# A change to a kernel

A Trainium2 kernel in raw Bass. Each change is traced through the code before it is run; then its result is given, and at the end why.

## The inputs

From the reference program:

~~~python
kernel_name = 'mk_flamingo_gated_d1_seqx_r8_79acd5'
~~~

The reference program's inputs, by name, type and shape:

~~~text
x: float32 [2, 512, 128]
ctx_1024: float32 [2, 154, 128]
g_xattn: float32 [1]
g_ffn: float32 [1]
L0_xattn_Wq: float32 [128, 128]
L0_xattn_Wk: float32 [128, 128]
L0_xattn_Wv: float32 [128, 128]
L0_xattn_Wo: float32 [128, 128]
L0_ffn_Wr: float32 [128, 8]
L0_ffn_W1: float32 [8, 128, 512]
L0_ffn_b1: float32 [8, 512]
L0_ffn_W2: float32 [8, 512, 128]
L0_ffn_b2: float32 [8, 128]
~~~

## The kernel

This version passes the check below. Parts that the changes do not touch are left out, as marked.

~~~python
from contextlib import ExitStack
import concourse.bass as bass
from concourse import mybir
F32 = mybir.dt.float32
F32R = mybir.dt.float32r
BF16 = mybir.dt.bfloat16
F16 = mybir.dt.float16
U32 = mybir.dt.uint32
ALU = mybir.AluOpType
ACT = mybir.ActivationFunctionType
AX = mybir.AxisListType
P = 128
B, S, D = 2, 512, 128
C = 154
H, HD = 16, 8
T = B * S
NT = T // P
QT = S // P
C1 = C - P
CP = P + 32
# ... lines 21 to 23 left out
TOPK = 2
CAP = max(1, int(T * 1.25 / E))
SLOTS = TOPK * CAP
ST = -(-SLOTS // P)
STORED = E - 2
# ... lines 29 to 31 left out
SCALE = float(HD) ** -0.5
# ... lines 33 to 35 left out
NG = 4 * B
VW = 32
ONES_AT = (2 * HD, HD + 1)
# ... lines 39 to 48 stand in the diff
            return stack.enter_context(nc.sbuf_tensor(name, shape, dt))
        def psum(name, shape, dt=F32):
            return stack.enter_context(nc.psum_tensor(name, shape, dt))
        def sem(name):
            return stack.enter_context(nc.semaphore(name))
        slots = nc.dram_tensor("slots", (PLACES, ROW), F32, kind="Internal").ap()
        results = nc.dram_tensor("results", (TOPK * T, D), F32, kind="Internal").ap()
        X = sb("X", [P, NT, D])
        CT = sb("CT", [P, B, P + 4 * 32])
        WQ, WK, WV, WO = (sb(n, [P, D]) for n in ("WQ", "WK", "WV", "WO"))
        WR = sb("WR", [P, E])
# ... lines 60 to 63 left out
        G = sb("G", [P, 2])
        zeros = sb("zeros", [P, D])
        slot0 = sb("slot0", [P, ROW])
        identf = sb("identf", [P, P])
# ... lines 68 to 73 stand in the diff
        pack_q = sb("pack_q", [P, 2, 4, 4, 4, HD], F32R)
        mask_q = sb("mask_q", [P, 4, P], BF16)
# ... lines 76 to 79 left out
        base = sb("base", [P, TOPK, E])
# ... lines 81 to 87 left out
        xn = xn_all[:, 0:NT * D].rearrange("p (n d) -> p n d", n=NT)
        xnT = xn_all[:, NT * D:2 * NT * D].rearrange("p (b q) -> p b q", b=B)
        q_all = sb("q_all", [P, 2 * B * S], F32R)
        qT = q_all[:, :].rearrange("p (w b q) -> p w b q", w=2, b=B)
# ... lines 92 to 98 stand in the diff
        w1_all = sb("w1_all", [P, E * 2 * F], F32R)
        k_pack = w1_all[:, SPLIT_FIRST * 2 * F:SPLIT_FIRST * 2 * F + 4 * B * CP].rearrange(
            "p (i b k) -> p i b k", i=4, b=B)
        k1 = shared[:, B * H * C:B * H * C + B * 4 * P].rearrange("p (b i j k) -> p b i j k", b=B, i=4, j=4)
        late = sb("late", [P, 2 * B * H * VW + 2 * S])
# ... lines 104 to 110 stand in the diff
        parts_all = sb("parts_all", [P, E * ST * ROW], F32R)
        pack_k_raw = q_pack_all[:, 0:2 * 4 * P].bitcast(F32).rearrange(
# ... lines 113 to 119 left out
        gate = sb("gate", [P, 2])
# ... lines 121 to 124 left out
        WOT = wo_wr[:, 0:D]
        WRC = wo_wr[:, D:D + E]
        WOR = sb("WOR", [P, E])
# ... lines 128 to 145 left out
        place_no = sb("place_no", [P, ON_CHIP, SLOTS])
        half_rows = ON_CHIP * QT * SLOTS
# ... lines 148 to 154 stand in the diff
        hT = late[:, 0:2 * FC * SLOTS].rearrange("p (t c s) -> p t c s", t=2, c=FC)
        hT_part = shared[:, 0:2 * 2 * FC * SLOTS].rearrange("p (t w c s) -> p t w c s", t=2, w=2, c=FC)
# ... lines 157 to 183 left out
        sc = psum("sc", [P, 4, 512])
        sc1 = psum("sc1", [P, 512])
        av = psum("av", [P, 512])
        turn = [psum(f"turn{n}", [P, 512]) for n in range(2)]
        x_in = [sem(f"x_in{b}") for b in range(B)]
        ctx_in, ctx_rep, wk_in, wv_in, wq_in, wo_in, small_in = (
            sem(n) for n in ("ctx_in", "ctx_rep", "wk_in", "wv_in", "wq_in", "wo_in", "small_in"))
# ... lines 191 to 193 left out
        consts1, consts2, consts3 = sem("consts1"), sem("consts2"), sem("consts3")
        laid = sem("laid")
        vec_step = sem("vec_step")
        var_ready, rstd_ready, xn_ready = sem("var_ready"), sem("rstd_ready"), sem("xn_ready")
        kv_ps, kT_ready, v_ready = (sem(n) for n in ("kv_ps", "kT_ready", "v_ready"))
        minus_ready, k_packed_ps, k_packed = sem("minus_ready"), sem("k_packed_ps"), sem("k_packed")
        q_packed_ps, q_packed = sem("q_packed_ps"), sem("q_packed")
        kT_split, kTr_first, kTr_ready, k_ready = sem("kT_split"), sem("kTr_first"), sem("kTr_ready"), sem("k_ready")
# ... lines 202 to 208 stand in the diff
        w_high, w_split, w_late_split = sem("w_high"), sem("w_split"), sem("w_late_split")
        upto_cleared = sem("upto_cleared")
        cleared, zeroed = sem("cleared"), sem("zeroed")
        gate_ready = sem("gate_ready")
# ... lines 213 to 224 left out
        back = [sem(f"back{n}") for n in range(2)]
# ... lines 226 to 234 left out
        blocks = ((0, QT), (QT, NT))
# ... lines 236 to 264 stand in the diff
            sp.dma_start(X[:, 0:QT, :], x_d[:, 0:QT, :]).then_inc(x_in[0], 16)
            sp.dma_start(CT[:, :, 0:C], ctxT[:, :, 0:C]).then_inc(ctx_in, 16)
            sp.dma_start(CT[:, :, C:CP], ctxT[:, :, 0:CP - C]).then_inc(ctx_in, 16)
            sp.dma_start(X[:, QT:NT, :], x_d[:, QT:NT, :]).then_inc(x_in[1], 16)
            sp.dma_start(WV[:, :], wvT).then_inc(wv_in, 16)
            sp.wait_ge(zero_ready, 1)
            sp.dma_start(slots.rearrange("(p n) r -> p n r", p=P),
                         slot0[:, :].unsqueeze(1).to_broadcast([P, PLACES // P, ROW])).then_inc(laid, 16)
# ... lines 273 to 307 left out
        def _(pool):
            steps = [0]
            def step(ins):
                steps[0] += 1
                ins.then_inc(pool_step, 1)
                pool.wait_ge(pool_step, steps[0])
# ... lines 314 to 318 left out
            step(pool.memset(head_mask[:, :, :], 1.0))
            step(pool.affine_select(out=identf[:, :], in_=identf[:, :], compare_op=ALU.not_equal, fill=1.0,
# ... lines 321 to 329 stand in the diff
                                    channel_multiplier=1))
            def packing(dst, part_of):
                for pair, part in enumerate(part_of):
                    m = dst[:, part, :, :, pair, :]
                    last = pool.affine_select(out=m, in_=m, compare_op=ALU.not_equal, fill=1.0, base=0,
                                              pattern=[[-HD, 4], [-32, 4], [-1, HD]], channel_multiplier=1)
                return last
            def root(tiles, n):
                pool.wait_ge(var_ready, n)
                nc.gpsimd.tensor_tensor(rstd[:, slice(*tiles)], mean_var[:, slice(*tiles), 1],
                                        half[:, slice(*tiles)], ALU.pow).then_inc(rstd_ready, 1)
            step(pool.memset(mask_q[:, :, :], 0.0))
            pool.affine_select(out=mask_q[:, :, :], in_=mask_q[:, :, :], compare_op=ALU.is_ge, fill=NEG,
# ... lines 343 to 389 stand in the diff
            pool.iota(expert_no[:, :], pattern=[[1, E]], base=0, channel_multiplier=0,
                      allow_small_or_imprecise_dtypes=True)
            pool.iota(base[:, :, :], pattern=[[CAP, TOPK], [SLOTS, E]], base=-1, channel_multiplier=0,
# ... lines 393 to 404 left out
            def split_weights(n):
                e = n // 2
                pool.wait_ge(w_in[e], 32)
                w, part = ((w1_whole(e), w1_part[:, e]), (w2_whole(e), w2_part(e)))[n % 2]
                step(pool.tensor_copy(part[:, 0], w))
# ... lines 410 to 420 stand in the diff
                pool.wait_ge(rows_ready, 1 if k == 0 else 2 + t - QT)
# ... lines 422 to 425 left out
                        bounds_check=E * SLOTS - 1, oob_is_err=False).then_inc(sent, 16)
# ... lines 427 to 433 stand in the diff
                if g == SPLIT_FIRST:
                    pool.wait_ge(pool_step, steps[0])
                    pool.iota(token_row, pattern=[[1, NT], [NT, P]], base=0, channel_multiplier=0,
# ... lines 437 to 456 left out
        def _(act):
            act.dma_start(WK[:, :], wkT).then_inc(wk_in, 16)
            act.dma_start(WQ[:, :], wqT).then_inc(wq_in, 16)
            def clear(dst, n):
# ... lines 461 to 467 stand in the diff
                act.wait_ge(xnT_ps, b + 1)
# ... lines 469 to 475 stand in the diff
            for i in range(4):
                act.wait_ge(k_packed_ps, i + 1)
                act.activation(k_pack[:, i], (sc1, av)[i % 2][:, 0:B * CP].rearrange("p (b k) -> p b k", b=B),
                               ACT.Identity, bias=minus_one[:, :]).then_inc(k_packed, 1)
            def place_values():
                act.wait_ge(kv_ps, 2)
                act.wait_ge(zeroed, 1)
                act.activation(v0[:, :, :, 0:HD],
                               av[:, 0:B * D].rearrange("p (b h d) -> p b h d", b=B, h=H),
                               ACT.Copy).then_inc(v_ready, 1)
                for j in range(4):
                    q = slice(32 * j, 32 * j + C1)
# ... lines 488 to 503 stand in the diff
                act.activation(w2_part(e)[:, 0], w2_whole(e), ACT.Copy).then_inc(w_high, 1)
# ... lines 505 to 511 stand in the diff
                act.wait_ge(diff_ready, k + 1)
                act.wait_ge(consts3, 2)
                act.activation(rows[:, tiles, D + 1], diff[:, tiles], ACT.Exp).then_inc(ediff_ready, 1)
            for g in range(NG):
# ... lines 516 to 530 stand in the diff
                    exp_of_difference(0)
            def normalised(tiles):
                act.wait_ge(shift_ready, 1)
                for t in range(*tiles):
                    act.activation(rows[:, t, 0:D], x1[:, t, :], ACT.Identity, bias=shift[:, t:t + 1],
                                   scale=rstd[:, t:t + 1]).then_inc(rows_ready, 1)
# ... lines 537 to 590 left out
            for h in range(2):
                act.wait_ge(sum_ps, h + 1)
# ... lines 593 to 610 stand in the diff
                              skip_group_check=True)
            def add_zeros(ps, n):
                for _ in range(n):
                    pe.matmul(ps.rearrange("p (n d) -> p n d", n=2), identb[:, :],
                              zeros[:, :].bitcast(BF16).unsqueeze(1).to_broadcast([P, 2, 2 * P]), start=False,
                              stop=False, skip_group_check=True)
            pe.wait_ge(zero_ready, 1)
            for n in (4, 4, 2):
                pe.matmul(sc[:, 3, 0:n * P].rearrange("p (n d) -> p n d", n=n), zeros[:, :],
                          zeros[:, :].unsqueeze(1).to_broadcast([P, n, P]), start=True, stop=True,
                          skip_group_check=True)
            pe.wait_ge(ctx_in, 32)
            pe.wait_ge(wk_in, 16)
            pe.matmul(sc1[:, 0:B * CP], WK[:, :], CT[:, :, 0:CP], start=True, stop=True).then_inc(kv_ps, 1)
# ... lines 625 to 632 stand in the diff
                for t in range(QT):
                    mm = pe.transpose(sc[:, b, t * P:t * P + P], xn[:, QT * b + t, :], identf[:, :])
                mm.then_inc(xnT_ps, 1)
# ... lines 636 to 642 stand in the diff
            pe.wait_ge(kT_split, 1)
            pe.wait_ge(pack_ready, 1)
            def pack_keys(i):
                if i >= 2:
                    pe.wait_ge(k_packed, i - 1)
                for part in range(2):
                    mm = pe.matmul((sc1, av)[i % 2][:, 0:B * CP],
                                   pack_k[:, part, i].rearrange("p j s d -> p (j s d)"),
                                   kT_part[:, part].rearrange("p b k -> p (b k)"), start=(part == 0),
# ... lines 652 to 673 stand in the diff
                              start=(part == 0), stop=False, skip_group_check=True)
# ... lines 675 to 688 stand in the diff
                                   skip_group_check=True)
                    if j % 2:
# ... lines 691 to 698 stand in the diff
                          skip_group_check=True).then_inc(sc_full, 1)
            def values(g):
                b, i = divmod(g, 4)
                if g and g % 2 == 0:
                    pe.wait_ge(oT_ready, g // 2)
                pe.wait_ge(sc_free, 3 * g + 3)
                pe.wait_ge(masked, g + 1)
                for j in range(4):
                    at = VW * (4 * j + i) - HD * (i % 2)
                    pe.matmul(av[32 * j:32 * j + VW, :],
                              v0[:, b].rearrange("p h d -> p (h d)")[:, at:at + VW], p0[:, g % 2, j, :],
                              start=(g % 2 == 0), stop=False, skip_group_check=True)
            def last_values(g):
                b, i = divmod(g, 4)
                at = 4 * VW * i - HD * (i % 2)
                pe.matmul(av[:, P:S], v1[:, b].rearrange("p i j d -> p (i j d)")[:, at:at + 4 * VW], p1[:, g % 2, :],
                          start=False, stop=True, skip_group_check=True).then_inc(pv_done, 1)
# ... lines 716 to 726 left out
                    pe.wait_ge(turn_free, use_of["fold", tiles[0] // QT * 2 + 1])
# ... lines 728 to 769 left out
            def router(part):
# ... lines 771 to 778 left out
                else:
                    pe.wait_ge(router_ready, 1)
                    for t in range(QT):
                        mm = pe.matmul(ps[:, t * E:t * E + E], xnT[:, part, t * P:t * P + P], WRC, start=(t == 0),
                                       stop=True, skip_group_check=True)
                    if part == 0:
                        mm = pe.matmul(ps[:, QT * E:QT * E + E], WOT, WRC, start=False, stop=True,
                                       skip_group_check=True)
# ... lines 787 to 796 stand in the diff
                pe.wait_ge(k_packed, 4)
                for b in range(B):
                    pe.matmul(av[:, b * D:b * D + D], CT[:, b, 0:P], WV[:, :], start=(b == 0), stop=True,
                              skip_group_check=True)
                for b in range(B):
                    mm = pe.matmul(av[:, (B + b) * D:(B + b) * D + D], CT[:, b, P:P + 128], WV[:, :],
                                   start=False, stop=True, skip_group_check=True)
                mm.then_inc(kv_ps, 1)
            pack_keys(0)
# ... lines 806 to 867 stand in the diff
                if g in ROUTER:
                    router(ROUTER[g])
            def gather_on_chip(e, k):
                ps = gathered(e)
                pe.wait_ge(sel_ready, 1 if k == 0 else e + 2)
                if k == 0:
                    pe.wait_ge(sc_free, 3 * NG)
                    pe.wait_ge(oT_ready, NG // 2)
# ... lines 876 to 969 left out
            def turn_sums(h):
# ... lines 971 to 974 left out
                mm.then_inc(sum_turned, 1)
# ... lines 976 to 982 left out
            for h in range(2):
# ... lines 984 to 990 stand in the diff
                dve.wait_ge(vec_step, steps[0])
# ... lines 992 to 1001 stand in the diff
                step(last)
                for t in range(*tiles):
                    last = dve.bn_aggr(mean_var[:, t, :], stats[:, t, :])
                step(last)
                v = mean_var[:, slice(*tiles), 1]
                dve.tensor_scalar(v, v, EPS, None, ALU.add).then_inc(var_ready, 1)
            def layernorm(tiles, src, dst, ready):
                norms[0] += 1
                dve.wait_ge(rstd_ready, norms[0])
                for t in range(*tiles):
                    last = dve.tensor_scalar(dst[:, t, 0:D], src[:, t, :], mean_var[:, t, 0:1],
                                             rstd[:, t:t + 1], ALU.subtract, ALU.mult)
# ... lines 1014 to 1023 stand in the diff
                dve.tensor_tensor(attn[:, :, pair % 2].rearrange("p t (j r d) -> p t j r d", j=4, r=2),
                                  ps[:, :, 0:2 * HD].rearrange("p (t j) (r d) -> p t j r d", t=QT, r=2),
                                  inv[:, pair].rearrange("p (t j) r -> p t j r", t=QT).unsqueeze(4)
                                  .to_broadcast([P, QT, 4, 2, HD]),
                                  ALU.mult).then_inc(turn_free, 1)
# ... lines 1029 to 1132 left out
            def place(k):
# ... lines 1134 to 1136 left out
                dve.tensor_tensor(picked[:, cols, :],
                                  ps[:, 0:(t1 - t0) * TOPK * E].rearrange("p (c e) -> p c e", e=E),
                                  onehot[:, t0:t1].rearrange("p t k e -> p (t k) e"),
                                  ALU.mult).then_inc(turn_free, 1)
                dve.wait_ge(turn_free, uses[0])
# ... lines 1142 to 1145 left out
                dve.tensor_tensor(slot_of[:, cols], first[:, cols], over[:, cols],
                                  ALU.add).then_inc(slot_ready, 1)
            dve.memset(pack_k_raw, 0.0)
# ... lines 1149 to 1157 stand in the diff
            step(dve.tensor_copy(kT_part[:, 0], kT[:, :, :]))
# ... lines 1159 to 1176 stand in the diff
                if n == 1:
                    choose(k)
                if n == 2:
                    residual(k)
# ... lines 1181 to 1198 stand in the diff
                if g == NG - 2:
                    layernorm(blocks[0], x1, rows, rows_ready)
# ... lines 1201 to 1203 left out
                if g == 1:
                    dve.wait_ge(rstd_ready, 2)
                    dve.tensor_tensor(std[:, :], mean_var[:, :, 1], rstd[:, :], ALU.mult)
                    dve.tensor_scalar(centre[:, :], identf[:, :], -1.0 / D, None, ALU.add).then_inc(centre_ready, 1)
# ... lines 1208 to 1322 left out
            for c in range(NPIECES):
# ... lines 1324 to 1326 left out
                dve.tensor_tensor(fin[:, tiles, :], fin[:, tiles, :], sc[:, h, at * P:(at + n) * P].rearrange(
                    "p (n d) -> p n d", n=n), ALU.add).then_inc(fin_ready, 1)
def kernel(x, ctx_1024, g_xattn, g_ffn, L0_xattn_Wq, L0_xattn_Wk, L0_xattn_Wv, L0_xattn_Wo,
# ... lines 1330 to 1334 left out
    arrays = {
        "x": np.reshape(x, (T, D)),
        "ctxT": np.transpose(ctx_1024, (2, 0, 1)),
        "gx": g_xattn,
        "gf": g_ffn,
        "wqT": np.transpose(L0_xattn_Wq),
        "wkT": np.transpose(L0_xattn_Wk),
        "wvT": np.transpose(L0_xattn_Wv),
        "woT": woT,
        "wr": L0_ffn_Wr,
        "w1": L0_ffn_W1,
        "b1T": np.transpose(np.reshape(L0_ffn_b1, (E, FC, P)), (2, 0, 1)),
# ... lines 1347 to 1351 left out
    for name, a in arrays.items():
        arrays[name] = a = np.ascontiguousarray(a)
        args.append(nc.dram_tensor(name, a.shape, mybir.dt.from_np(a.dtype), kind="ExternalInput").ap())
# ... lines 1355 to 1358 left out
~~~

## The check

Each version is built for the chip and then run in the instruction-level simulator with its race detector on. The run must end, and the outputs must be finite and agree with the reference within bounds. A version can fail by a data race, a semaphore race, a deadlock, NaN or inf, wrong values, a read of memory that it has not written, or a refusal by the build. The simulator fills memory that was never written with NaN and refuses most reads of bytes that still belong to an earlier tile.

## Change 1, to the kernel above

~~~diff
--- before.py
+++ after.py
@@ -39,10 +39,12 @@
 SPLIT_FIRST = 4
 ON_CHIP = 2
 PRODUCTS = ((0, 0), (0, 1), (1, 0))
-def groups_of_heads(qt):
+HALF = P // 2
+HH = H // 2
+def pieces_of_half(b, qt):
     if qt == 0:
-        return [(4 * n, 4, P) for n in range(4)]
-    return [(0, 3, C), (3, 3, C), (6, 3, C), (9, 3, C), (12, 2, C), (14, 2, C)]
+        return [((0, 2), (2, 4), (6, 2)), ((0, 4), (4, 4), None)][b]
+    return [((0, 2), (2, 3), (5, 3)), ((0, 3), (3, 3), (6, 2))][b]
 def build(nc, x, ctxT, gx, gf, wqT, wkT, wvT, woT, wr, w1, b1T, w2, b2T, out):
     with ExitStack() as stack:
         def sb(name, shape, dt=F32):
@@ -68,6 +70,7 @@
         identb = sb("identb", [P, P], BF16)
         identr = sb("identr", [P, P], F32R)
         head_mask = sb("head_mask", [P, 4, 4])
+        half_mask = sb("half_mask", [P, 4, 2])
         block_mask = sb("block_mask", [P, 4])
         minus_raw = sb("minus_raw", [P, 4, 2])
         minus_one = sb("minus_one", [P, 1])
@@ -92,7 +95,7 @@
         kT = sb("kT", [P, B, CP])
         kT_part = sb("kT_part", [P, 2, B, CP], F32R)
         shared = sb("shared", [P, B * H * C + B * 4 * P], F32R)
-        kTr = shared[:, 0:B * H * C].rearrange("p (b h k) -> p b h k", b=B, h=H)
+        kTr = shared[:, 0:B * HH * C].rearrange("p (b h k) -> p b h k", b=B, h=HH)
         q_pack_all = sb("q_pack_all", [P, 4 * B * S], F32R)
         q_pack = q_pack_all[:, :].rearrange("p (i b q) -> p i b q", i=4, b=B)
         pack_k = q_pack_all[:, 0:2 * 4 * P].rearrange("p (w i j s d) -> p w i j s d", w=2, i=4, j=4, s=4)
@@ -104,7 +107,7 @@
         v_all = late[:, 0:2 * B * H * VW]
         v0 = v_all[:, 0:B * H * VW].rearrange("p (b h d) -> p b h d", b=B, h=H)
         v1 = v_all[:, B * H * VW:2 * B * H * VW].rearrange("p (b i j d) -> p b i j d", b=B, i=4, j=4)
-        top = sb("top", [P, QT, H, 4 * HD], F32R)
+        top = sb("top", [P, QT, 2, HH, 4 * HD], F32R)
         p0_all = sb("p0_all", [P, 2 * 4 * S])
         p0 = p0_all[:, :].rearrange("p (t j q) -> p t j q", t=2, j=4)
         p1 = sb("p1", [P, 2, Q1])
@@ -148,7 +151,7 @@
         sel_first = parts_all[:, 0:half_rows].rearrange("p (e t s) -> p e t s", e=ON_CHIP, t=QT)
         sel_last = shared[:, 0:2 * 2 * FC * SLOTS].rearrange("p (e x) -> p e x", e=ON_CHIP)[
             :, :, 0:QT * SLOTS].rearrange("p e (t s) -> p e t s", t=QT)
-        rows_part = top[:, :, :, :].rearrange("p t h d -> p (t h d)").rearrange("p (w t d) -> p w t d", w=2, t=NT)
+        rows_part = top[:, :, :, :, :].rearrange("p t a h d -> p (t a h d)").rearrange("p (w t d) -> p w t d", w=2, t=NT)
         def sel(e, t):
             return sel_first[:, e, t, :] if t < QT else sel_last[:, e, t - QT, :]
         xsT = q_all[:, 0:2 * 2 * SLOTS].rearrange("p (t w s) -> p t w s", t=2, w=2)
@@ -202,7 +205,7 @@
         xnT_ps, xnT_ready, q_ps, q_high, q_ready = (
             sem(n) for n in ("xnT_ps", "xnT_ready", "q_ps", "q_high", "q_ready"))
         turn_full, turn_free = sem("turn_full"), sem("turn_free")
-        pack_ready = sem("pack_ready")
+        pack_ready, ones_laid = sem("pack_ready"), sem("ones_laid")
         sc_full, sc_free, pv_done = sem("sc_full"), sem("sc_free"), sem("pv_done")
         masked = sem("masked")
         oT_ready = sem("oT_ready")
@@ -236,29 +239,19 @@
         HALVES = ((QT, QT + 2), (QT + 2, NT))
         BESIDE = [(5, 0, 0), (6, 0, 2)]
         BEHIND = [(5, 0, 1), (6, 0, 3)]
-        ROUTER = {2: "weights", 3: 0, 5: 1}
-        maxima_todo = [(b, qt, *h) for b in range(B) for i in range(4) for qt in range(QT)
-                       for h in groups_of_heads(qt) if h[0] // 4 == i]
-        shares = (7, 8, 6, 6, 6, 5, 5, 1)
-        maxima_first = maxima_todo[:shares[0]]
-        FIRST_HEADS = 6
-        def maxima_beside(g, n):
-            todo = maxima_todo[sum(shares[:g + 1]):sum(shares[:g + 2])]
-            cut = (0, 1, 2, 3, 4, 5, None) if g else (0, 1, 2, 4, 5, 6, None)
-            return todo[cut[n]:cut[n + 1]]
+        ROUTER = {2: "weights", 3: 0, 4: 1}
         FOLD = (3, 5, 7, 9)
-        turns = shares[0] * ["maximum"] + [("pack", 0)]
-        for g in range(NG + 2):
-            turns += ["maximum" for n in (0, 1) for _ in maxima_beside(g, n)]
-            turns += [("fold", FOLD.index(g))] if g in FOLD else []
-            turns += ["maximum" for _ in maxima_beside(g, 2)]
-            turns += ["after" for when, _, _ in BESIDE if when == g]
-            turns += [("pack", g + 1)] if g + 1 < NG else []
-            turns += ["maximum" for n in (3, 4, 5) for _ in maxima_beside(g, n)]
-            turns += ["after" for when, _, _ in BEHIND if when == g]
-            turns += ["router"] if g in ROUTER else []
-        def fold_use(pair):
-            return sum(t[0] != "pack" for t in turns[:turns.index(("fold", pair)) + 1])
+        FIRST_HEADS = 2
+        maxima_todo = [(b, qt, *pieces_of_half(b, qt)[n], P if qt == 0 else C)
+                       for b in range(B) for n in range(3) for qt in range(QT) if pieces_of_half(b, qt)[n]]
+        maxima_first = maxima_todo[:4]
+        shares = ((1, 1, 1, 1, 0), (1, 1, 1, 1, 0), (1, 1, 0, 0, 1), (0, 1, 1, 0, 1), (1, 1, 1, 0, 1), (0, 1, 0, 0, 0))
+        def maxima_at(g, n):
+            if g >= len(shares):
+                return []
+            before = len(maxima_first) + sum(sum(x) for x in shares[:g]) + sum(shares[g][:n])
+            return maxima_todo[before:before + shares[g][n]]
+        homes = []
         block = stack.enter_context(nc.Block())
         @block.sync
         def _(sp):
@@ -321,9 +314,10 @@
                                     base=0, pattern=[[-1, P]], channel_multiplier=1))
             step(pool.affine_select(out=head_mask[:, :, :], in_=head_mask[:, :, :], compare_op=ALU.is_ge,
                                     fill=0.0, base=0, pattern=[[-HD, 4], [-32, 4]], channel_multiplier=1))
-            pool.affine_select(out=head_mask[:, :, :], in_=head_mask[:, :, :], compare_op=ALU.is_ge,
-                               fill=0.0, base=HD - 1, pattern=[[HD, 4], [32, 4]],
-                               channel_multiplier=-1).then_inc(consts1, 1)
+            step(pool.affine_select(out=head_mask[:, :, :], in_=head_mask[:, :, :], compare_op=ALU.is_ge,
+                                    fill=0.0, base=HD - 1, pattern=[[HD, 4], [32, 4]], channel_multiplier=-1))
+            pool.tensor_tensor(half_mask[:, :, :], head_mask[:, :, 0:2], head_mask[:, :, 2:4],
+                               ALU.add).then_inc(consts1, 1)
             step(pool.memset(minus_raw[:, :, :], 0.0))
             step(pool.affine_select(out=minus_raw[:, :, :], in_=minus_raw[:, :, :], compare_op=ALU.not_equal,
                                     fill=-1.0, base=-3 * HD, pattern=[[-32, 4], [-1, 2]],
@@ -343,47 +337,58 @@
                                base=0, pattern=[[0, 4], [-1, P]], channel_multiplier=1)
             pool.tensor_copy(identr[:, :], identf[:, :])
             pool.tensor_copy(identb[:, :], identf[:, :]).then_inc(consts2, 1)
-            root((0, QT), 1)
-            root((QT, NT), 2)
-            pool.wait_ge(cleared, 1)
-            packing(pack_k, [kp for kp, qp in PRODUCTS]).then_inc(pack_ready, 1)
-            packing(pack_q, [qp for kp, qp in PRODUCTS]).then_inc(pack_ready, 1)
-            pool.wait_ge(ctx_in, 32)
-            for b in range(B):
-                pool.tensor_copy(CT[:, b, CP:P + 4 * 32].rearrange("p (j k) -> p j k", k=32),
-                                 CT[:, b, P:CP].unsqueeze(1).to_broadcast([P, 3, 32])).then_inc(ctx_rep, 1)
-            def keys_for_max(b, h0):
-                pool.tensor_tensor(kTr[:, b, h0:H],
-                                   kT_part[:, 0, b, 0:C].unsqueeze(1).to_broadcast([P, H - h0, C]),
-                                   head_mask[:, :, :].rearrange("p i j -> p (i j)")[:, h0:H].unsqueeze(2)
-                                   .to_broadcast([P, H - h0, C]), ALU.mult).then_inc(kTr_ready, 1)
-            pool.wait_ge(kT_split, 1)
-            keys_for_max(0, FIRST_HEADS)
-            pool.wait_ge(zeroed, 1)
-            for r in range(2):
-                c = ONES_AT[r]
-                step(pool.memset(v0[:, :, :, :].rearrange("p b (n r) d -> p b n r d", r=2)[:, :, :, r, c:c + 1], 1.0))
-                for j in range(4):
-                    step(pool.memset(v1[32 * j:32 * j + C1, :, :, j, :].rearrange(
-                        "p b (n r) d -> p b n r d", r=2)[:, :, :, r, c:c + 1], 1.0))
             step(pool.memset(block_mask[:, :], 1.0))
             step(pool.affine_select(out=block_mask[:, :], in_=block_mask[:, :], compare_op=ALU.is_ge,
                                     fill=0.0, base=0, pattern=[[-32, 4]], channel_multiplier=1))
             step(pool.affine_select(out=block_mask[:, :], in_=block_mask[:, :], compare_op=ALU.is_ge,
                                     fill=0.0, base=31, pattern=[[32, 4]], channel_multiplier=-1))
+            root((0, QT), 1)
+            pool.wait_ge(cleared, 1)
+            packing(pack_k, [kp for kp, qp in PRODUCTS]).then_inc(pack_ready, 1)
+            root((QT, NT), 2)
+            packing(pack_q, [qp for kp, qp in PRODUCTS]).then_inc(pack_ready, 1)
+            def keys_for_max(b, h0):
+                pool.tensor_tensor(kTr[:, b, h0:HH],
+                                   kT_part[:, 0, b, 0:C].unsqueeze(1).to_broadcast([P, HH - h0, C]),
+                                   half_mask[:, :, :].rearrange("p i j -> p (i j)")[:, h0:HH].unsqueeze(2)
+                                   .to_broadcast([P, HH - h0, C]), ALU.mult).then_inc(kTr_ready, 1)
+            pool.wait_ge(ctx_in, 32)
+            for b in range(B):
+                pool.tensor_copy(CT[:, b, CP:P + 4 * 32].rearrange("p (j k) -> p j k", k=32),
+                                 CT[:, b, P:CP].unsqueeze(1).to_broadcast([P, 3, 32])).then_inc(ctx_rep, 1)
+            pool.wait_ge(kT_split, 1)
+            keys_for_max(0, FIRST_HEADS)
             step(pool.memset(mask_k1[:, :], 0.0))
             for j in range(4):
                 m = mask_k1[32 * j:32 * j + 32, :]
                 step(pool.affine_select(out=m, in_=m, compare_op=ALU.is_ge, fill=NEG, base=0,
                                         pattern=[[1, 32]], channel_multiplier=-1))
             pool.memset(ones[:, :], 1.0).then_inc(consts3, 1)
-            pool.wait_ge(k_packed, 4)
-            for b in range(B):
+            def last_keys_of(b):
                 pool.tensor_tensor(k1[:, b], k_pack[:, :, b, P:CP].unsqueeze(2).to_broadcast([P, 4, 4, 32]),
                                    block_mask[:, :].unsqueeze(1).unsqueeze(3).to_broadcast([P, 4, 4, 32]),
                                    ALU.mult).then_inc(k_ready, 1)
+            pool.wait_ge(k_packed, 4)
+            last_keys_of(0)
+            pool.wait_ge(zeroed, 1)
+            for r in range(2):
+                c = ONES_AT[r]
+                step(pool.memset(v0[:, :, :, :].rearrange("p b (n r) d -> p b n r d", r=2)[:, :, :, r, c:c + 1], 1.0))
+                for j in range(4):
+                    last = pool.memset(v1[32 * j:32 * j + C1, :, :, j, :].rearrange(
+                        "p b (n r) d -> p b n r d", r=2)[:, :, :, r, c:c + 1], 1.0)
+                    if r == 0 or j < 3:
+                        step(last)
+            last.then_inc(ones_laid, 1)
+            keys_for_max(1, 0)
+            def later_keys(g):
+                pool.wait_ge(sc_free, 3 * g + 3)
+                m = p0[:, g % 2, :, 0:P]
+                pool.affine_select(out=m, in_=m, compare_op=ALU.is_ge, fill=0.0, base=0,
+                                   pattern=[[0, 4], [1, P]], channel_multiplier=-1).then_inc(masked, 1)
+            later_keys(0)
             pool.memset(upto[:, :], 1.0).then_inc(upto_cleared, 1)
-            keys_for_max(1, 0)
+            last_keys_of(1)
             pool.wait_ge(upto_cleared, 1)
             pool.affine_select(out=upto[:, :], in_=upto[:, :], compare_op=ALU.is_ge, fill=0.0,
                                base=0, pattern=[[1, P]], channel_multiplier=-1)
@@ -410,11 +415,6 @@
                 last = pool.tensor_tensor(part[:, 1], w, part[:, 0], ALU.subtract)
                 if n % 2:
                     last.then_inc(w_split, 1)
-            def later_keys(g):
-                pool.wait_ge(sc_free, 3 * g + 2)
-                m = p0[:, g % 2, :, 0:P]
-                pool.affine_select(out=m, in_=m, compare_op=ALU.is_ge, fill=0.0, base=0,
-                                   pattern=[[0, 4], [1, P]], channel_multiplier=-1).then_inc(masked, 1)
             def send(k, t, choices=range(TOPK)):
                 pool.wait_ge(slot_ready, k + 1)
                 pool.wait_ge(ediff_ready, k + 1)
@@ -427,7 +427,8 @@
             for g in range(NG):
                 if g == NG - 1:
                     root(blocks[0], 3)
-                later_keys(g)
+                if g:
+                    later_keys(g)
                 if g < SPLIT_FIRST:
                     split_weights(2 * g)
                     split_weights(2 * g + 1)
@@ -461,7 +462,7 @@
                 return act.activation(dst, zeros[:, :].unsqueeze(1).to_broadcast([P, n, D]), ACT.Copy)
             act.wait_ge(zero_ready, 1)
             clear(v_all[:, :], 2 * B * H * VW // D).then_inc(zeroed, 1)
-            clear(top[:, :, :, :].rearrange("p t h d -> p (t h d)"), QT * H * 4 * HD // D).then_inc(zeroed, 1)
+            clear(top[:, :, :, :, :].rearrange("p t a h d -> p (t a h d)"), QT * H * 4 * HD // D).then_inc(zeroed, 1)
             act.wait_ge(kv_ps, 1)
             act.activation(kT[:, :, :], sc1[:, 0:B * CP], ACT.Copy).then_inc(kT_ready, 1)
             def turned_rows(b):
@@ -469,7 +470,7 @@
                 act.activation(xnT[:, b, :], sc[:, b, :], ACT.Copy).then_inc(xnT_ready, 1)
             def high_queries(b):
                 act.wait_ge(q_ps, b + 1)
-                act.activation(qT[:, 0, b, :], (sc[:, 2, :], sc1[:, :])[b], ACT.Copy).then_inc(q_high, 1)
+                act.activation(qT[:, 0, b, :], (sc[:, 2, :], av[:, :])[b], ACT.Copy).then_inc(q_high, 1)
             turned_rows(0)
             high_queries(0)
             act.wait_ge(minus_ready, 1)
@@ -488,16 +489,11 @@
                     last_keys = av[q, B * D:2 * B * D].rearrange("p (b j i d) -> p b j i d", b=B, j=4, i=4)
                     act.activation(v1[q, :, :, j, 0:HD], last_keys[:, :, j], ACT.Copy).then_inc(v_ready, 1)
             turned_rows(1)
-            place_values()
-            high_queries(1)
             def pack(g):
                 act.wait_ge(q_packed_ps, g + 1)
-                act.activation(q_pack[:, g % 4, g // 4, :], turn[turns.index(("pack", g)) % 2][:, :],
-                               ACT.Copy).then_inc(q_packed, 1)
+                act.activation(q_pack[:, g % 4, g // 4, :], sc1[:, :], ACT.Copy).then_inc(q_packed, 1)
             act.wait_ge(k_packed, 4)
             pack(0)
-            act.wait_ge(small_in, 64)
-            act.activation(gate[:, :], G[:, :], ACT.Tanh).then_inc(gate_ready, 1)
             def high_weights(e):
                 act.wait_ge(w_in[e], 32)
                 act.activation(w1_part[:, e, 0], w1_whole(e), ACT.Copy)
@@ -505,7 +501,7 @@
             def copy_values(pair):
                 act.wait_ge(pv_done, 2 * pair + 2)
                 if pair >= 2:
-                    act.wait_ge(turn_full, fold_use(pair - 2))
+                    act.wait_ge(q_packed_ps, NG)
                 act.activation(oT[:, pair % 2, :], av[:, :], ACT.Copy).then_inc(oT_ready, 1)
             def exp_of_difference(k):
                 tiles = slice(*blocks[k])
@@ -516,15 +512,20 @@
                 t = g % 2
                 if g >= 2:
                     act.wait_ge(pv_done, g - 1)
-                for pair in range(2):
-                    heads = slice(2 * pair, 2 * pair + 2)
-                    act.wait_ge(sc_full, 3 * g + pair + 1)
-                    act.activation(p0[:, t, heads, :], sc[:, heads, :], ACT.Exp,
-                                   scale=SCALE).then_inc(sc_free, 1)
+                act.wait_ge(sc_full, 3 * g + 1)
+                act.activation(p0[:, t, 0:2, :], sc[:, 0:2, :], ACT.Exp, scale=SCALE).then_inc(sc_free, 1)
                 act.wait_ge(sc_full, 3 * g + 3)
                 act.activation(p1[:, t, :], sc1[:, 0:Q1], ACT.Exp, scale=SCALE).then_inc(sc_free, 1)
+                act.activation(p0[:, t, 2:4, :], sc[:, 2:4, :], ACT.Exp, scale=SCALE).then_inc(sc_free, 1)
+                if g == 0:
+                    place_values()
                 if g + 1 < NG:
                     pack(g + 1)
+                if g == 0:
+                    high_queries(1)
+                if g == 1:
+                    act.wait_ge(small_in, 64)
+                    act.activation(gate[:, :], G[:, :], ACT.Tanh).then_inc(gate_ready, 1)
                 if g >= 2 and g % 2 == 0:
                     copy_values(g // 2 - 1)
                 if g == NG - 1:
@@ -593,18 +594,22 @@
                 act.activation(sumT[:, h, :], turn[h][:, :], ACT.Copy).then_inc(sum_copied, 1)
         @block.tensor
         def _(pe):
-            uses, full = [0], [0]
-            occupied = [None, None]
-            def bank(reader=None):
+            uses, full, in_scores = [0], [0], [0]
+            occupied = [0, 0]
+            def bank():
                 n = uses[0] % 2
                 uses[0] += 1
                 if occupied[n]:
-                    pe.wait_ge(*occupied[n])
-                if reader is None:
-                    full[0] += 1
-                    reader = (turn_free, full[0])
-                occupied[n] = reader
+                    pe.wait_ge(turn_free, occupied[n])
+                full[0] += 1
+                occupied[n] = full[0]
+                homes.append(turn[n])
                 return turn[n]
+            def bank_of_scores(n):
+                full[0] += 1
+                in_scores[0] = full[0]
+                homes.append(sc[:, n, :])
+                return sc[:, n, :]
             def fill(ps, n):
                 for _ in range(n):
                     pe.matmul(ps, identb[:, :], mask_q[:, :, :].rearrange("p h k -> p (h k)"), start=True, stop=True,
@@ -625,8 +630,8 @@
             def queries(b):
                 pe.wait_ge(xnT_ready, b + 1)
                 if b:
-                    pe.wait_ge(k_packed, 3)
-                pe.matmul((sc[:, 2, :], sc1[:, :])[b], WQ[:, :], xnT[:, b, :], start=True,
+                    pe.wait_ge(v_ready, 5)
+                pe.matmul((sc[:, 2, :], av[:, :])[b], WQ[:, :], xnT[:, b, :], start=True,
                           stop=True).then_inc(q_ps, 1)
             def turn_rows(b):
                 pe.wait_ge(xn_ready, b + 1)
@@ -636,7 +641,7 @@
             pe.wait_ge(wq_in, 16)
             pe.wait_ge(consts1, 1)
             pe.wait_ge(consts2, 1)
-            fill(sc[:, 3, :], 12)
+            fill(sc[:, 3, :], 6)
             turn_rows(0)
             fill(sc[:, 3, :], 4)
             queries(0)
@@ -652,22 +657,25 @@
                                    stop=(part == 1))
                 mm.then_inc(k_packed_ps, 1)
             use_of = {}
-            def maxima(todo):
+            def maxima(todo, places=None):
                 for b, qt, h0, nh, keys in todo:
-                    ps = bank()
-                    use_of["maxima", 4 * b + h0 // 4] = full[0]
-                    if h0 % 4 + nh > 4:
-                        use_of["maxima", 4 * b + h0 // 4 + 1] = full[0]
-                    o = ps[:, 0:nh * keys].rearrange("p (h k) -> p h k", h=nh)
-                    mm = pe.matmul(o, qT[:, 0, b, qt * P:qt * P + P], kTr[:, b, h0:h0 + nh, 0:keys],
-                                   start=True, stop=(qt >= 2), skip_group_check=True)
-                    if qt == 0:
-                        mm = pe.matmul(o, identb[:, :], mask_q[:, 0:nh, :], start=False, stop=True,
-                                       skip_group_check=True)
-                    if qt == 1:
-                        mm = pe.matmul(o[:, :, P:C], identb[:, :], mask_q[:, 0:nh, 0:C1], start=False,
-                                       stop=True, skip_group_check=True)
-                    mm.then_inc(turn_full, 1)
+                    pair = [bank_of_scores(n) for n in places] if places else [bank() for _ in range(2)]
+                    outs = [ps[:, 0:nh * keys].rearrange("p (h k) -> p h k", h=nh) for ps in pair]
+                    for i in range(h0 // 2, (h0 + nh - 1) // 2 + 1):
+                        use_of["maxima", 4 * b + i] = full[0]
+                    for a, o in enumerate(outs):
+                        r = slice(HALF * a, HALF * a + HALF)
+                        mm = pe.matmul(o, qT[r, 0, b, qt * P:qt * P + P], kTr[r, b, h0:h0 + nh, 0:keys],
+                                       start=True, stop=(qt >= 2), skip_group_check=True)
+                        if qt >= 2:
+                            mm.then_inc(turn_full, 1)
+                    for o in outs:
+                        if qt == 0:
+                            pe.matmul(o, identb[:, :], mask_q[:, 0:nh, :], start=False, stop=True,
+                                      skip_group_check=True).then_inc(turn_full, 1)
+                        if qt == 1:
+                            pe.matmul(o[:, :, P:C], identb[:, :], mask_q[:, 0:nh, 0:C1], start=False,
+                                      stop=True, skip_group_check=True).then_inc(turn_full, 1)
             def pack_dims(b, i, ps):
                 for part in range(2):
                     pe.matmul(ps, pack_q[:, part, i].rearrange("p j s d -> p (j s d)"), qT[:, part, b, :],
@@ -675,14 +683,17 @@
             def pack_maxima(i, ps):
                 for t in range(QT):
                     mm = pe.matmul(ps[:, t * P:t * P + P],
-                                   top[:, t, 4 * i:4 * i + 4, :].rearrange("p j s -> p (j s)"), identr[:, :],
+                                   top[:, t, :, 2 * i:2 * i + 2, :].rearrange("p a j s -> p a (j s)"), identr[:, :],
                                    start=False, stop=True, skip_group_check=True)
                 return mm
             def scores(g):
                 b, i = divmod(g, 4)
                 pe.wait_ge(q_packed, g + 1)
                 if g:
-                    pe.wait_ge(sc_free, 3 * g - 1)
+                    pe.wait_ge(sc_free, 3 * g)
+                else:
+                    pe.wait_ge(xnT_ready, 2)
+                pe.wait_ge(turn_free, in_scores[0])
                 for j in range(4):
                     q = slice(32 * j, 32 * j + 32)
                     mm = pe.matmul(sc[:, j, :], k_pack[q, i, b, 0:P], q_pack[q, i, b, :], start=True, stop=True,
@@ -691,8 +702,6 @@
                         mm.then_inc(sc_full, 1)
             def last_scores(g):
                 b, i = divmod(g, 4)
-                if g:
-                    pe.wait_ge(sc_free, 3 * g)
                 pe.matmul(sc1[:, 0:Q1], k1[:, b, i].rearrange("p j k -> p (j k)"), q_pack[:, i, b, P:S],
                           start=True, stop=False, skip_group_check=True)
                 pe.matmul(sc1[:, 0:32], identb[:, :], mask_k1[:, :], start=False, stop=True,
@@ -787,10 +796,11 @@
                 mm.then_inc(turn_full, 1)
             def pack(g):
                 b, i = divmod(g, 4)
-                ps = bank((q_packed, g + 1))
-                pack_dims(b, i, ps[:, :])
+                if g:
+                    pe.wait_ge(sc_free, 3 * g - 1)
+                pack_dims(b, i, sc1[:, :])
                 pe.wait_ge(turn_free, use_of["maxima", g])
-                pack_maxima(i, ps).then_inc(q_packed_ps, 1)
+                pack_maxima(i, sc1).then_inc(q_packed_ps, 1)
             def project_values():
                 pe.wait_ge(wv_in, 16)
                 pe.wait_ge(ctx_rep, B)
@@ -806,62 +816,59 @@
             pe.wait_ge(consts2, 1)
             pe.wait_ge(kTr_first, 1)
             pe.wait_ge(q_high, 1)
-            maxima(maxima_first[0:2])
+            maxima(maxima_first[0:1])
             pack_keys(1)
+            maxima(maxima_first[1:2], (0, 3))
+            pack_keys(2)
             maxima(maxima_first[2:3])
-            pack_keys(2)
-            maxima(maxima_first[3:4])
             pack_keys(3)
-            maxima(maxima_first[4:5])
             turn_rows(1)
-            maxima(maxima_first[5:6])
+            pe.wait_ge(turn_free, in_scores[0])
+            maxima(maxima_first[3:4], (0, 3))
             project_values()
-            maxima(maxima_first[6:])
-            queries(1)
             pe.wait_ge(pack_ready, 2)
             pe.wait_ge(q_ready, 1)
             pack(0)
             pe.wait_ge(consts3, 1)
             for g in range(NG + 2):
+                if g < NG:
+                    scores(g)
+                if g % 4 == 0 and g < NG:
+                    pe.wait_ge(k_ready, g // 4 + 1)
+                if g < NG:
+                    last_scores(g)
                 if g == 0:
                     pe.wait_ge(kTr_ready, 1)
                 if g == 2:
                     pe.wait_ge(kTr_ready, 2)
-                maxima(maxima_beside(g, 0))
-                if g < NG:
-                    scores(g)
-                maxima(maxima_beside(g, 1))
-                if g == 0:
-                    pe.wait_ge(k_ready, 1)
-                    pe.wait_ge(q_ready, 2)
-                if g < NG:
-                    last_scores(g)
+                    pe.wait_ge(q_high, 2)
                 if g == NG + 1:
                     pe.wait_ge(sc_free, 3 * NG)
                     fill(sc[:, 0, :], 4)
                 if g in FOLD:
                     fold_parts(FOLD.index(g))
-                maxima(maxima_beside(g, 2))
-                if g == 5:
-                    fill(av[:, :], 3)
-                if g == 6:
-                    add_zeros(av[:, :], 4)
+                maxima(maxima_at(g, 0))
+                if g == 1:
+                    pe.wait_ge(q_ready, 2)
+                    pe.wait_ge(ones_laid, 1)
+                if 1 <= g <= NG:
+                    values(g - 1)
+                    last_values(g - 1)
+                if maxima_at(g, 1):
+                    pe.wait_ge(sc_free, 3 * g + 1)
+                    maxima(maxima_at(g, 1), (0, 1))
                 for when, k, n in BESIDE:
                     if when == g:
                         post(k, n)
+                maxima(maxima_at(g, 2))
+                if maxima_at(g, 3):
+                    pe.wait_ge(sc_free, 3 * g + 3)
+                    maxima(maxima_at(g, 3), (2, 3))
                 if g + 1 < NG:
                     pack(g + 1)
-                maxima(maxima_beside(g, 3))
-                if g == 1:
-                    pe.wait_ge(v_ready, 5)
-                if 1 <= g <= NG:
-                    values(g - 1)
-                maxima(maxima_beside(g, 4))
-                if 1 <= g <= NG:
-                    last_values(g - 1)
-                maxima(maxima_beside(g, 5))
-                if g == 3:
-                    pe.wait_ge(k_ready, 2)
+                if g == 0:
+                    queries(1)
+                maxima(maxima_at(g, 4))
                 for when, k, n in BEHIND:
                     if when == g:
                         post(k, n)
@@ -984,7 +991,7 @@
                 turn_sums(h)
         @block.vector
         def _(dve):
-            steps, uses, banks, norms = [0], [0], [0], [0]
+            steps, uses, norms = [0], [0], [0]
             def step(ins):
                 steps[0] += 1
                 ins.then_inc(vec_step, 1)
@@ -992,10 +999,7 @@
             def bank():
                 uses[0] += 1
                 dve.wait_ge(turn_full, uses[0])
-                banks[0] += 1
-                return turn[(banks[0] - 1) % 2]
-            def pass_bank():
-                banks[0] += 1
+                return homes[uses[0] - 1]
             def statistics(tiles, src):
                 for t in range(*tiles):
                     last = dve.bn_stats(stats[:, t, :], src[:, t, :])
@@ -1014,10 +1018,11 @@
                 last.then_inc(ready, 1)
             def maxima(todo):
                 for b, qt, h0, nh, keys in todo:
-                    ps = bank()
-                    dve.tensor_reduce(top[:, qt, h0:h0 + nh, 3 * HD],
-                                      ps[:, 0:nh * keys].rearrange("p (h k) -> p h k", h=nh),
-                                      AX.X, ALU.max).then_inc(turn_free, 1)
+                    for a in range(2):
+                        ps = bank()
+                        dve.tensor_reduce(top[:, qt, a, h0:h0 + nh, 3 * HD],
+                                          ps[:, 0:nh * keys].rearrange("p (h k) -> p h k", h=nh),
+                                          AX.X, ALU.max).then_inc(turn_free, 1)
             def normalise(pair):
                 ps = bank()[:, :].rearrange("p (n d) -> p n d", d=VW)
                 step(dve.reciprocal(inv[:, pair], ps[:, :, 2 * HD:2 * HD + 2]))
@@ -1149,9 +1154,9 @@
             dve.memset(pack_q_raw, 0.0).then_inc(cleared, 1)
             dve.wait_ge(x_in[0], 16)
             statistics((0, QT), X)
+            layernorm((0, QT), X, xn, xn_ready)
             dve.wait_ge(x_in[1], 16)
             statistics((QT, NT), X)
-            layernorm((0, QT), X, xn, xn_ready)
             dve.wait_ge(consts2, 1)
             dve.tensor_reduce(minus_one[:, :], minus_raw[:, :, :], AX.XY, ALU.add).then_inc(minus_ready, 1)
             dve.wait_ge(kT_ready, 1)
@@ -1159,18 +1164,17 @@
             dve.tensor_tensor(kT_part[:, 1], kT[:, :, :], kT_part[:, 0], ALU.subtract).then_inc(kT_split, 1)
             dve.tensor_tensor(kTr[:, 0, 0:FIRST_HEADS],
                               kT_part[:, 0, 0, 0:C].unsqueeze(1).to_broadcast([P, FIRST_HEADS, C]),
-                              head_mask[:, :, :].rearrange("p i j -> p (i j)")[:, 0:FIRST_HEADS].unsqueeze(2)
+                              half_mask[:, :, :].rearrange("p i j -> p (i j)")[:, 0:FIRST_HEADS].unsqueeze(2)
                               .to_broadcast([P, FIRST_HEADS, C]), ALU.mult).then_inc(kTr_first, 1)
             layernorm((QT, NT), X, xn, xn_ready)
             def low_queries(b):
                 dve.wait_ge(q_high, b + 1)
-                dve.tensor_tensor(qT[:, 1, b, :], (sc[:, 2, :], sc1[:, :])[b], qT[:, 0, b, :],
+                dve.tensor_tensor(qT[:, 1, b, :], (sc[:, 2, :], av[:, :])[b], qT[:, 0, b, :],
                                   ALU.subtract).then_inc(q_ready, 1)
+            dve.wait_ge(zeroed, 2)
+            maxima(maxima_first[0:2])
             low_queries(0)
-            dve.wait_ge(zeroed, 2)
-            maxima(maxima_first)
-            pass_bank()
-            low_queries(1)
+            maxima(maxima_first[2:4])
             def after(k, n):
                 if n == 0:
                     copy_turned(attnT, k)
@@ -1181,18 +1185,17 @@
                 if n == 3:
                     place(k)
             for g in range(NG + 2):
-                maxima(maxima_beside(g, 0))
-                maxima(maxima_beside(g, 1))
                 if g in FOLD:
                     normalise(FOLD.index(g))
-                maxima(maxima_beside(g, 2))
+                maxima(maxima_at(g, 0))
+                if g == 1:
+                    low_queries(1)
+                maxima(maxima_at(g, 1))
                 for when, k, n in BESIDE:
                     if when == g:
                         after(k, n)
-                if g + 1 < NG:
-                    pass_bank()
-                for n in (3, 4, 5):
-                    maxima(maxima_beside(g, n))
+                for n in (2, 3, 4):
+                    maxima(maxima_at(g, n))
                 for when, k, n in BEHIND:
                     if when == g:
                         after(k, n)
~~~

### Trace

1. Hunks in order.
- `pieces_of_half`, `HALF`, `HH` replace `groups_of_heads`.
- `half_mask` is new (32 bytes per partition). `kTr` holds 8 half-heads instead of 16, and `top` becomes `[P, QT, 2, HH, 32]`.
- `ones_laid` is a new semaphore. The `turns` bookkeeping gives way to `shares` and `homes`, and ROUTER part 1 moves from g=5 to g=4.
- Pool: `half_mask` is built; block_mask, roots, ones, k1 and `later_keys(0)` are reordered, and `later_keys` now waits `3g+3`.
- Act: high_queries(1) reads `av`; pack reads `sc1`; the exps run p0 low, p1, p0 high; place_values, gate and the copy_values wait move.
- PE: `bank`, `bank_of_scores`, maxima as two 64-row matmuls, pack in `sc1`, new loop order. DVE: `homes`, two reduces per piece, new order.

2. Head arithmetic. `head_mask` puts head (i,j) on partitions 32j+8i. `half_mask` adds columns j and j+2, so entry 2i+jj has ones on 32jj+8i and on 64+32jj+8i. With `r = slice(HALF * a, ...)` each half contracts only its own head j=2a+jj. `pack_maxima` takes `top[:, t, :, 2i:2i+2, :]` in order a, jj, s, which is j=2a+jj again. Two free dims with M=128 stay within the operand's start-plus-step/count form. Values agree.

3. List lengths. b=0 gives 4+4+4=12 pieces, b=1 gives 4+4+3=11, 23 in all. First 4, then shares 4,4,3,3,4,1=19. Total 23, so nothing is dropped. The largest outputs are 4*128=512 and 3*154=462 columns, within a bank.

4. Is each piece issued before its pack looks up `use_of`? pack(0) needs b=0 n=0, the first four (full 8). pack(1) at g=0 needs n=1, which is all of g=0. pack(2) at g=1 needs n=1 and n=2, done by position 3. pack(4) at g=3 needs b=1 n=0, whose last piece is g=3 position 1. pack(5) at g=4 needs n=1, finished at position 1. pack(7) at g=6 needs n=2, finished at g=5. All entries exist and cover the last writer.

5. WAR on `top`. b=1 n=0 (g=2) overwrites heads 0-3, read by pack(0) and pack(1), issued earlier. n=1 reaches heads 4-7 at g=3, after pack(3) at g=2. DVE writes only after turn_full, and the Trainium skill on TensorE says matmuls complete in program order. Closed.

6. Banks of the first four. Piece 0: turn 0,1 (full 1,2). Piece 1: sc 0,3 (3,4); sc 0 was read by turned_rows(0), closed by xnT_ready 1 in queries(0). Piece 2: turn 0,1 waits turn_free 1 and 2. Piece 3: sc 0,3 after `pe.wait_ge(turn_free, in_scores[0])` = 4. scores(0) then waits q_ready 1 (sc 2), xnT_ready 2 (sc 1), turn_free 8 (sc 0,3). Each has a wait.

7. Do the two row halves collide? They write separate banks, and the mask matmul follows as a full-array instruction. The row-tile warning in the Trainium skill's PSUM page concerns one shared bank; here `outs` are distinct. The turn_full increments sit on the last matmul of each bank, low half first, and DVE reads a=0 then a=1.

8. The loop's sc banks. Act increments 3g+1 after sc 0:2, 3g+2 after sc1, 3g+3 after sc 2:4. Pieces at position 1 use (0,1) after 3g+1; position 3 uses (2,3) after 3g+3. scores(g+1) waits sc_free 3g+3 and in_scores. DVE reading sc 0,1 beside Act reading sc 2,3 touches different banks. No conflict.

9. `sc1`. pack(0) follows k_packed 4. last_scores(g) follows q_packed g+1, which means Act's copy is done. pack(g+1) waits sc_free 3g+2, after the p1 exp. The removed wait in last_scores is covered by `3 * g` in scores.

10. `av`. project_values follows k_packed 4. queries(1) waits v_ready 5 (1+4 increments). Act reads it for q_high 2, and DVE subtracts for q_ready 2. values(0) at g=1 waits q_ready 2 and ones_laid. Maxima of b=1 start at g=2 behind q_high 2 and kTr_ready 2.

11. `ones_laid`. The only memset without a step is r=1, j=3, and it carries the increment; the earlier ones are waited on by Pool. Act writes columns 0:8 while Pool writes 9 or 16, disjoint. The zeroed wait comes first.

12. Cycle hunt at the start. Pool root 1 needs DVE statistics 1, while DVE layernorm 1 needs root 1. packing needs `cleared`, set earlier. root 2 needs var_ready 2, before which DVE waits on Pool only for root 1. DVE minus_ready, kTr_first and layernorm 2 need nothing later. PE pack_keys(2) needs k_packed 1, which Act gives. DVE's first two pieces need turn_full 4, reached after pack_keys(1).

13. Trip 0. Act exps, place_values, pack(1), high_queries(1); PE pieces, pack(1), queries(1). Pool reaches later_keys(0) after k_ready 1, consts3 and ones, so sc_free 3 is reachable. k_ready 2 comes after it and is first needed at g=4. Trip 1: DVE does maxima_at(1,0), then low_queries(1), and PE waits q_ready 2 right after that piece. No cycle.

14. Trip 6 and last. copy_values(2) waits q_packed_ps 8, already met by Act's pack(7) just before. It covers fold 0 (g=3); copy_values(3) covers fold 1 (g=5, before pack(7)). oT reuse is safe.

15. DVE order against `homes`. PE: fold, 0, 1, BESIDE, 2, 3, 4, BEHIND, router. DVE: normalise, 0, 1, BESIDE, 2, 3, 4, BEHIND. The PE block is traced before the vector block, so homes is filled. The DVE side of the router and the gate_ready consumer are left out, and the verdict does not guess at them.

16. half_mask readers. Pool steps the second affine_select before adding. DVE waits consts2, raised later on Pool after further steps; Pool's own read lies behind many steps. Both inputs share start partitions. Each core reads its own partitions.

17. Weighing: no fault found in printed lines. The riskiest new access is the maxima in the score banks, closed by the sc_free waits and `pe.wait_ge(turn_free, in_scores[0])`. Remaining doubt lies in the unseen gate and router lines. The forecast is a pass.

Verdict before the run: it passes the check (chance of passing: 75 in 100).

### Result

The version was refused by the build.

~~~text
AssertionError: matmul: the stationary operand (lhsT) lowers to [[2048, 128], [256, 2], [1, 64]], which must be a [K, M] pattern with exactly one free dimension (got 3 dims including the partition dim); slice or rearrange lhsT so its free dims merge (the compiler back end: "RHS AP can only have one free dimension")
  line 595, in build: @block.tensor
  line 831, in _: pack(0)
  line 803, in pack: pack_maxima(i, sc1).then_inc(q_packed_ps, 1)
  line 685, in pack_maxima: mm = pe.matmul(ps[:, t * P:t * P + P],
~~~

## Trying a fix

The build refuses the stationary operand in `pack_maxima`, first reached from `pack(0)`. `top` is `[P, QT, 2, HH, 4 * HD]`: a partition row is 4*2*8*32 = 2048 elements. Taking `top[:, t, :, 2 * i:2 * i + 2, :]` gives two halves 256 apart, each a run of 2*32 = 64: the message's [2048, 128], [256, 2], [1, 64]. The gap prevents a merge into one free dimension. The change's new `top` declaration set this off; trace step 2 wrongly admitted two dimensions.

A repair can make a, jj, s of each group i adjacent, still in the order j = 2a+jj. Swapping only a and the half-head axis would permute the packed heads. Grouping `top` by i fits, provided the vector engine splits its writes at group borders, because pieces may start at an odd half-head.

~~~diff
--- before.py
+++ after.py
@@ -108,5 +108,5 @@
         v0 = v_all[:, 0:B * H * VW].rearrange("p (b h d) -> p b h d", b=B, h=H)
         v1 = v_all[:, B * H * VW:2 * B * H * VW].rearrange("p (b i j d) -> p b i j d", b=B, i=4, j=4)
-        top = sb("top", [P, QT, 2, HH, 4 * HD], F32R)
+        top = sb("top", [P, QT, HH // 2, 4, 4 * HD], F32R)
         p0_all = sb("p0_all", [P, 2 * 4 * S])
         p0 = p0_all[:, :].rearrange("p (t j q) -> p t j q", t=2, j=4)
@@ -684,5 +684,5 @@
                 for t in range(QT):
                     mm = pe.matmul(ps[:, t * P:t * P + P],
-                                   top[:, t, :, 2 * i:2 * i + 2, :].rearrange("p a j s -> p a (j s)"), identr[:, :],
+                                   top[:, t, i, :, :].rearrange("p j s -> p (j s)"), identr[:, :],
                                    start=False, stop=True, skip_group_check=True)
                 return mm
@@ -1021,7 +1021,12 @@
                     for a in range(2):
                         ps = bank()
-                        dve.tensor_reduce(top[:, qt, a, h0:h0 + nh, 3 * HD],
-                                          ps[:, 0:nh * keys].rearrange("p (h k) -> p h k", h=nh),
-                                          AX.X, ALU.max).then_inc(turn_free, 1)
+                        for i in range(h0 // 2, (h0 + nh - 1) // 2 + 1):
+                            lo, hi = max(h0, 2 * i), min(h0 + nh, 2 * i + 2)
+                            j0 = 2 * a + lo - 2 * i
+                            last = dve.tensor_reduce(
+                                top[:, qt, i, j0:j0 + hi - lo, 3 * HD],
+                                ps[:, (lo - h0) * keys:(hi - h0) * keys].rearrange("p (h k) -> p h k", h=hi - lo),
+                                AX.X, ALU.max)
+                        last.then_inc(turn_free, 1)
             def normalise(pair):
                 ps = bank()[:, :].rearrange("p (n d) -> p n d", d=VW)
~~~

Each stationary slice is now 4*32 = 128 adjacent elements, one free dimension, in head order. The size of `top` stays 2048 elements, so the five-axis flattenings for `rows_part` and clearing still fit. Each bank is reduced in two or three parts, but only the last raises `turn_free`, so the counts hold and in-order completion covers the earlier parts. The main risk is a later fault hidden by this early refusal, in the reordered score banks or left-out lines. Chance of passing: 72 in 100.

The patched version failed with a data race.

~~~text
RaceCondition: Serialization hazard (Pool instruction with Q7 core 0 writing SBUF partitions 96-111 then Pool instruction with Q7 core 6 writing SBUF partitions 96-111): the earlier instruction is Pool instruction #52 and engine Pool is only synchronized with Pool instructions through #51 when the current instruction issues; two Q7 cores both reading, or both writing, the same 16 SBUF partitions at the same time can corrupt data and hang the Pool engine (seen on trn2 hardware). Make the Pool engine wait for the earlier instruction's completion before it issues the current one.
Earlier instruction:
I-217 :  PL Memset wait:S[pool_step]>=26 out=[dt.float32@late_set+296169:[[3072, 26], [256, 4]]] mode=Const constant=1065353216  update:S[ones_laid]++1
Current instruction:
[cut]
~~~

### A second try, on top of the first

The first try cured the operand refusal; this is another fault that refusal hid. The earlier instruction is a Pool memset incrementing `ones_laid`. Its offset 296169 is 96*3072+1024+128+96+9: `v1`, r=1, j=3, column 9, the 26 partitions from 96. Q7 cores count from the operand's start partition, so core 0 writes 96-111. The current instruction is cut; the next printed Pool instruction, likely the one meant, is `keys_for_max(1, 0)`, which starts at partition 0 and gives 96-111 to core 6. The change replaced this memset's `step` with `last.then_inc(ones_laid, 1)`, so Pool waits only through instruction #51, not #52. Trace step 11 saw the missing step but missed this. Pool must wait on `ones_laid`; the other partition-offset memsets and the `mask_k1` selects keep `step`.

~~~diff
--- before.py
+++ after.py
@@ -381,4 +381,5 @@
                         step(last)
             last.then_inc(ones_laid, 1)
+            pool.wait_ge(ones_laid, 1)
             keys_for_max(1, 0)
             def later_keys(g):
~~~

Pool now waits for the memset's own increment before `keys_for_max(1, 0)` issues, so core 0 and core 6 can no longer write 96-111 together. The increment depends only on that memset, and the tensor engine's wait for at least 1 is unaffected, so no cycle appears. `pool_step` counts stay as they were. The remaining risk is a later race or wrong value in the reordered score banks or left-out lines, not yet reached when this fault stopped the run. Chance of passing: 72 in 100.

The patched version passed the check.

The run confirms both patches together (not run on a chip): the grouped operand builds, and the Pool wait removes the race. The wait cures it, giving up only possible overlap between the last memset and `keys_for_max(1, 0)`. The regrouped `top` costs extra reduces. The first try's "two or three parts" is false: two half-heads need one part, three or four need two.

## Why change 1 failed

Outside DoubleRow, a stationary operand must come down to exactly one free dimension; the builder's message states this for the operand here. Before the change, `4 * i:4 * i + 4` cut one contiguous run from `[P, QT, H, 4 * HD]`.

The second rule is that the Q7 cores are counted from the operand's start partition, and two of them must not both read, or both write, the same 16 partitions at once. Before the change, a `step` around every one of the memsets of `v0` and `v1` made Pool wait for its completion.

On a chip. The build refuses this version, so no program exists and nothing reaches a chip.

The trace in hindsight. Step 2 went wrong. It reached the very operand and closed it with "Two free dims with M=128 stay within the operand's start-plus-step/count form". That form is the general SBUF operand layout; that a stationary operand may use all of it was assumed.

The printed code gave a warning. The removed line merged everything with `"p j s -> p (j s)"`, and other stationary operands, such as `pack_q[:, part, i].rearrange("p j s d -> p (j s d)")` and `k1[:, b, i].rearrange("p j k -> p (j k)")`, also merge to one free dim. Only the new line kept `a` apart.

Step 11 named the memset without a `step` and closed it on disjoint columns and on the waits before it. It did not ask what Pool issues next, nor from which start partition. Step 16's "Each core reads its own partitions" concerns operands that share a start, so it does not carry over.

The value arithmetic of step 2 holds: order a, jj does give slot 2a+jj. The counts in steps 3 and 4 also recount correctly. Step 17 ranked the score banks as the main risk, while the runs found both faults elsewhere; the patched version passes with those banks as the change left them.

To carry over. When a change reorders the dims of a tile that feeds a matmul as its stationary operand, work out the steps of the slice and check that its free dims merge into a single one, as the builder's message requires. When it drops a wait after a Pool instruction, compare the start partitions of that instruction's operands with those of every Pool instruction issued before Pool next waits for its completion; where two cores could then both read, or both write, the same 16 partitions, keep a wait.
